# A change to a kernel

A Trainium2 kernel in raw Bass. Each change is traced through the code before it is run; then its result is given, and at the end why.

## The inputs

From the reference program:

~~~python
kernel_name = 'mk_adj_preln_d4_adj_r2_86c03c'
~~~

The reference program's inputs, by name, type and shape:

~~~text
x: float32 [4096, 64]
adj: float32 [4096, 4096]
L0_gnn_t: float32 [1]
L1_gnn_weight: float32 [64, 64]
L2_gnn_W: float32 [64, 64]
L2_gnn_b: float32 [64]
L3_gnn_W_gat: float32 [64, 64]
L3_gnn_a_gat: float32 [128, 1]
L3_gnn_w_ih_e: float32 [192, 128]
L3_gnn_w_hh_e: float32 [192, 64]
L3_gnn_b_ih_e: float32 [192]
L3_gnn_b_hh_e: float32 [192]
L3_gnn_w_ih_n: float32 [192, 64]
L3_gnn_w_hh_n: float32 [192, 64]
L3_gnn_b_ih_n: float32 [192]
L3_gnn_b_hh_n: float32 [192]
~~~

## The kernel

This version passes the check below. Parts that the changes do not touch are left out, as marked.

~~~python
from contextlib import ExitStack
import numpy as np
import concourse.bass as bass
from concourse import mybir
F32 = mybir.dt.float32
F32R = mybir.dt.float32r
BF16 = mybir.dt.bfloat16
ALU = mybir.AluOpType
ACT = mybir.ActivationFunctionType
AX_X = mybir.AxisListType.X
P = 128
EPS = 1e-5
F_CONST, B_CONST, R_CONST = 1.0, 0.1, 0.01
ALPHA = 0.2
NEG_INF = -9000000000000000.0
ABSENT = -3.0e38
def gnn_stack(nc, x, adj, bd1, w2s, b2, wgat_t2, a2, wih_n_t, b_in, we1, we2, haug, out):
    N, D = x.shape
    RT = N // P
    IT = 4
    BLK = IT * P
    NB = N // BLK
    NQ = 4
    QC = N // NQ
    NT = N // P
    NS = NT // 2
    SQ = NS // NQ
    G3 = 3 * D
    EV = G3 + 2
    GT = 4
    NG = NT // GT
    NSLOT = 4
    turned_dram = nc.dram_tensor("turned_adj", (NB, NG, P, GT * BLK), F32, kind="Internal").ap()
# ... lines 34 to 36 left out
    out_rows = out.rearrange("(b t p) d -> b p t d", t=IT, p=P)
    with ExitStack() as ctx:
        def sb(name, shape, dt=F32):
            return ctx.enter_context(nc.sbuf_tensor(name, shape, dt))
# ... lines 41 to 47 stand in the diff
        groups = spill[:].rearrange("p (g k n) -> p g k n", g=NSLOT, k=GT)
# ... lines 49 to 60 stand in the diff
        saved = sb("saved", [P, 4, BLK])
        diag_sq = sb("diag_sq", [P, IT, P])
        ident = sb("ident", [P, P])
        ones = sb("ones", [P, D])
        dN = sb("dN", [P, RT])
        b2_sb = sb("b2_sb", [P, D])
        b_in_sb = sb("b_in_sb", [P, D])
        bd1_sb = sb("bd1_sb", [P, 2 * D])
        w2s_sb = sb("w2s_sb", [P, D])
        wg_sb = sb("wg_sb", [D, 2 * D])
        a2_sb = sb("a2_sb", [D, 2])
        wn_sb = sb("wn_sb", [D, G3])
        we1_sb = sb("we1_sb", [P, EV])
        we2_sb = sb("we2_sb", [P, EV])
        haug_sb = sb("haug_sb", [D + 2, 512])
        v2_sb = sb("v2_sb", [P, G3])
# ... lines 77 to 81 left out
        hrow = sb("hrow", [P, IT, D])
        wrow = sb("wrow", [P, IT, D])
        sgn_blk = sb("sgn_blk", [P, IT, NQ])
        pos_blk = sb("pos_blk", [P, IT, NQ])
        sgn_n = sb("sgn_n", [P, RT])
        pos_n = sb("pos_n", [P, RT])
        junk_a = sb("junk_a", [P, QC], BF16)
        junk_v = sb("junk_v", [P, QC], BF16)
        dsign = sb("dsign", [P, 2, RT])
        cnt = sb("cnt", [P, RT, 3])
# ... lines 92 to 107 stand in the diff
        nat_loaded = [sem(f"nat_loaded{i}") for i in range(NQ)]
        ident_made = sem("ident_made")
        consts_made = sem("consts_made")
        prod_made = sem("prod_made")
# ... lines 112 to 114 left out
        step_used = sem("step_used")
        even_out = sem("even_out")
        odd_out = sem("odd_out")
        signs_done = sem("signs_done")
        above_done = sem("above_done")
        counts_taken = sem("counts_taken")
# ... lines 121 to 126 stand in the diff
        tail_ready = sem("tail_ready")
        rows_ready = sem("rows_ready")
        hT_made = sem("hT_made")
        hT_saved = sem("hT_saved")
# ... lines 131 to 133 left out
        v_ready = sem("v_ready")
        e_ready = sem("e_ready")
        p_ready = sem("p_ready")
        t_ready = sem("t_ready")
        g_ready = sem("g_ready")
        r_ready = sem("r_ready")
        pn_ready = sem("pn_ready")
        n_ready = sem("n_ready")
        out_ready = sem("out_ready")
        stored = sem("stored")
        below_counted = sem("below_counted")
        below_summed = sem("below_summed")
        any_below_ready = sem("any_below_ready")
        block = ctx.enter_context(nc.Block())
        def over_blocks(eng, body, last_apart):
            body(0, True, False)
            with eng.Fori(1, NB - 1 if last_apart else NB) as b:
                body(b, False, False)
            if last_apart:
                body(NB - 1, False, True)
        def either_way(eng, pass3):
            eng.wait_ge(any_below_ready, 1)
            some = eng.value_load(any_below[0:1, 0:1], min_val=0, max_val=1)
            with eng.If(some != 0):
# ... lines 158 to 163 stand in the diff
        def all_spilled(eng):
            for k in range(NSLOT):
                eng.wait_ge(spilled[k], 16 * (NG // NSLOT) * NB)
        @block.sync
        def _(sp):
            for g in range(RT // LG):
                sp.dma_start(X[:, g * LG:(g + 1) * LG, :], x_rows[:, g * LG:(g + 1) * LG, :]).then_inc(x_loaded[g], 16)
# ... lines 171 to 173 left out
            def spill_group(b, g):
                sp.wait_ge(even_out, b * NS + (g + 1) * GT // 2)
                sp.wait_ge(odd_out, b * NS + (g + 1) * GT // 2)
                sp.dma_start(turned_dram[b, g], spill[:, (g % NSLOT) * GT * BLK:(g % NSLOT + 1) * GT * BLK])\
# ... lines 178 to 183 left out
            with sp.Fori(1, NB) as b:
                for q in range(NQ):
                    spill_group(b - 1, 2 * q)
                    spill_group(b - 1, 2 * q + 1)
                    sp.wait_ge(turned, (b - 1) * NT + (q + 1) * 2 * SQ + 4)
# ... lines 189 to 193 left out
            sp.wait_ge(turned, NB * NT)
# ... lines 195 to 199 left out
            for p in (1, 2):
                if p == 2:
                    for q in range(NQ):
                        sp.wait_ge(step_used, (NB - 1) * NS + (q + 1) * SQ)
                        load_turned(0, q)
                with sp.Fori(1, NB) as b:
                    for q in range(NQ):
                        sp.wait_ge(step_used, ((p - 1) * NB + b - 1) * NS + (q + 1) * SQ)
                        load_turned(b, q)
        @block.gpsimd
        def _(pool):
            nc.gpsimd.memset(ident[:], 0.0)
            pool.drain()
            nc.gpsimd.affine_select(out=ident[:], in_=ident[:], compare_op=ALU.not_equal, fill=1.0, base=0,
                                    pattern=[[-1, P]], channel_multiplier=1).then_inc(ident_made, 1)
            with nc.allow_non_contiguous_dma(reason="the diagonal"):
                loads = [(w2s_sb, w2s), (wg_sb, wgat_t2), (a2_sb, a2), (wn_sb, wih_n_t),
                         (we1_sb, we1), (we2_sb, we2), (haug_sb, haug),
                         (b2_sb, b2.to_broadcast([P, D])), (b_in_sb, b_in.to_broadcast([P, D]))]
                for dst, src in loads:
                    pool.dma_start(dst[:, 0:src.shape[1]], src).then_inc(w_loaded, 16)
                diag = bass.AP(tensor=adj.tensor, offset=adj.offset, ap=[[N + 1, P], [P * (N + 1), RT], [1, 1]])
                pool.dma_start(dN[:].rearrange("p (t o) -> p t o", o=1), diag).then_inc(w_loaded, 16)
            with pool.Fori(0, NB) as b:
                pool.wait_ge(out_ready, b * IT + IT)
                pool.dma_start(out_rows[b], X[:, bass.ds(b * IT, IT), :]).then_inc(stored, 16)
# ... lines 226 to 228 left out
        def _(pe):
            def turn(b, s):
                if s % SQ == 0:
                    pe.wait_ge(nat_loaded[(s // SQ) % NQ], 16 * (b + s // NS + 1))
                for c in (2 * s, 2 * s + 1):
                    q, k = (c // (2 * SQ)) % NQ, c % (2 * SQ)
                    for it in range(IT):
                        ins = pe.transpose(PS[:, TURN + c % 2, it * P:(it + 1) * P],
# ... lines 237 to 261 stand in the diff
                    ins.then_inc(acc_full, 1)
            def tail12(p, b):
                pe.wait_ge(acc_saved, p * NB + b + 1)
# ... lines 265 to 294 stand in the diff
                    for s in range(NS):
                        if p == 0:
                            pe.wait_ge(even_out, b * NS + s + 1)
                            pe.wait_ge(odd_out, b * NS + s + 1)
                            if not (last and s == NS - 1):
                                turn(b, s + 1)
# ... lines 301 to 307 stand in the diff
                            pe.wait_ge(rows_ready, p * NB)
                        if p == 2:
                            pe.wait_ge(masked, b * NS + s + 1)
                        if not first and p == 1 and s == 8:
                            pe.wait_ge(rows_ready, NB + b)
                        products(p, b, s, below)
                        if not first and p < 2 and s == 2:
# ... lines 315 to 324 stand in the diff
            turn(0, 0)
# ... lines 326 to 336 stand in the diff
            turn_h3(NB - 1)
            pe.wait_ge(hT_saved, NB)
            def pass3(below):
                over_blocks(pe, pass_block(2, below), False)
                for it in range(IT):
                    tail3(NB - 1, it, below)
            either_way(pe, pass3)
        @block.scalar
        def _(act):
            def out_even(b, s):
                g, k = divmod(2 * s, GT)
                act.wait_ge(turned, b * NT + 2 * s + 1)
                if k == 0:
                    group_free(act, b, g)
                nc.scalar.copy(groups[:, g % NSLOT, k, :], PS[:, TURN, :]).then_inc(even_out, 1)
            def count_signs(b, s, first):
                q, it = s // SQ, s % SQ
                act.drain()
                if s == 0 and not first:
                    act.wait_ge(counts_taken, b)
                nc.scalar.activation(junk_a[:], nat[:, q, it, :], ACT.Sign,
                                     accum_out=sgn_blk[:, it, q:q + 1]).then_inc(signs_done, 1)
            def save(p, b):
                act.wait_ge(*((acc_full, b + 1) if p == 0 else (step_used, (b + 1) * NS)))
                nc.scalar.copy(saved[:, 0, :], PS[:, ACC_A, :]).then_inc(acc_saved, 1)
            def deviations(n_before, tiles):
                act.wait_ge(var_ready, n_before + 1)
                nc.scalar.activation(st[:, 3, 0:tiles], st[:, 2, 0:tiles], ACT.Sqrt, bias=eps_sb[:],
# ... lines 365 to 386 stand in the diff
                        if p == 0:
                            out_even(b, s)
                        if not first and s == 0 and p < 2:
                            save(p, b - 1)
                        if p == 0 and first and s // SQ + 1 < RT // LG and s % 2 == 0:
                            deviations(2 * (s // SQ + 1) + s % SQ // 2, LG)
                        if p == 0:
                            count_signs(b, s, first)
                        if not first and p < 2 and s == 5:
                            deviations(2 * (RT // LG) + p * NB + b - 1, IT)
                        if not first and p == 1 and s == 10:
# ... lines 398 to 412 stand in the diff
            act.wait_ge(consts_made, 1)
            for n in range(2):
                deviations(n, LG)
            over_blocks(act, pass_block(0), True)
            save(0, NB - 1)
            deviations(2 * (RT // LG) + NB - 1, IT)
            all_spilled(act)
            over_blocks(act, pass_block(1), False)
            save(1, NB - 1)
# ... lines 422 to 433 stand in the diff
                return col.rearrange("p (t o) -> p t o", o=1).to_broadcast([P, n, D])
            def norm_a(src, tiles):
                dve.tensor_reduce(st[:, 0, 0:tiles], src, AX_X, ALU.add)
                dve.drain()
                dve.tensor_scalar(st[:, 1, 0:tiles], st[:, 0, 0:tiles], 1.0 / D, None, ALU.mult)
                dve.drain()
                dve.tensor_tensor(xc[:, 0:tiles, :], src, wide(st[:, 1, 0:tiles], tiles), ALU.subtract)
                dve.drain()
                dve.tensor_tensor(sq[:, 0:tiles, :], xc[:, 0:tiles, :], xc[:, 0:tiles, :], ALU.mult)
                dve.drain()
                dve.tensor_reduce(st[:, 2, 0:tiles], sq[:, 0:tiles, :], AX_X, ALU.add).then_inc(var_ready, 1)
            def norm_b(dst, tiles, n_before):
                dve.wait_ge(std_ready, n_before + 1)
                dve.reciprocal(st[:, 4, 0:tiles], st[:, 3, 0:tiles])
                dve.drain()
                return dve.scalar_tensor_tensor(dst, xc[:, 0:tiles, :], 0.0, wide(st[:, 4, 0:tiles], tiles),
                                                ALU.max, ALU.mult)
            def out_odd(b, s):
                g, k = divmod(2 * s + 1, GT)
                dve.wait_ge(turned, b * NT + 2 * s + 2)
                if k == 1:
                    group_free(dve, b, g)
                dve.tensor_copy(groups[:, g % NSLOT, k, :], PS[:, TURN + 1, :]).then_inc(odd_out, 1)
            def count_above(b, s):
                q, it = s // SQ, s % SQ
                dve.drain()
                dve.tensor_scalar(junk_v[:], nat[:, q, it, :], 0.0, None, ALU.is_gt, ALU.add,
                                  accum_out=pos_blk[:, it, q:q + 1]).then_inc(above_done, 1)
            def take_counts(b):
                dve.drain()
                dve.wait_ge(signs_done, (b + 1) * NQ * IT)
                dve.tensor_reduce(sgn_n[:, bass.ds(b * IT, IT)], sgn_blk[:], AX_X, ALU.add)
                dve.tensor_reduce(pos_n[:, bass.ds(b * IT, IT)], pos_blk[:], AX_X, ALU.add).then_inc(counts_taken, 1)
# ... lines 467 to 481 stand in the diff
                norm_b(H2[:, bass.ds(b * IT, IT), :], IT, 2 * (RT // LG) + b).then_inc(rows_ready, 1)
# ... lines 483 to 489 stand in the diff
                dve.drain()
                norm_a(X[:, t, :], IT)
            def tail2_b(b):
                t = bass.ds(b * IT, IT)
                norm_b(hrow[:], IT, 2 * (RT // LG) + NB + b)
                dve.drain()
                dve.tensor_copy(H3[:, t, :], hrow[:])
                dve.tensor_copy(H3HL[:, t, 0:D], hrow[:])
# ... lines 498 to 516 stand in the diff
            def make_diag(b):
                dve.tensor_tensor(diag_sq[:], ident[:].rearrange("p (o q) -> p o q", o=1).to_broadcast([P, IT, P]),
                                  dN[:, bass.ds(b * IT, IT)].rearrange("p (t o) -> p t o", o=1).to_broadcast([P, IT, P]),
                                  ALU.mult).then_inc(diag_made, 1)
# ... lines 521 to 588 stand in the diff
                        if p == 0:
                            out_odd(b, s)
                        if p == 0 and first and (g := s // SQ + 1) < RT // LG:
                            if s % SQ == 0:
                                first_norm(g)
                            if s % SQ == 2:
                                second_norm(g)
                        if p == 0:
                            count_above(b, s)
                            if s == NS - 1:
                                take_counts(b)
                        if p < 2 and not first and s == 3:
                            (tail1_a, tail2_a)[p](b - 1)
                        if p < 2 and not first and s == 6:
                            (tail1_b, tail2_b)[p](b - 1)
# ... lines 604 to 621 stand in the diff
                                own_terms(b, below)
                return body
            def first_norm(g):
                t = slice(g * LG, (g + 1) * LG)
                dve.wait_ge(x_loaded[g], 16)
                norm_a(X[:, t, :], LG)
                norm_b(H01[:, t, 0:D], LG, 2 * g)
                dve.drain()
                dve.scalar_tensor_tensor(X[:, t, :], H01[:, t, 0:D], -B_CONST, X[:, t, :], ALU.mult, ALU.add)
            def second_norm(g):
                t = slice(g * LG, (g + 1) * LG)
                dve.drain()
                norm_a(X[:, t, :], LG)
                norm_b(H01[:, t, D:2 * D], LG, 2 * g + 1).then_inc(h_ready, 1)
            def take_products():
# ... lines 637 to 645 stand in the diff
                dve.tensor_scalar(dsign[:, 1, :], dN[:], 0.0, None, ALU.is_lt)
                dve.tensor_tensor(sgn_n[:], pos_n[:], sgn_n[:], ALU.subtract)
                dve.drain()
                dve.tensor_reduce(below_p[:], sgn_n[:], AX_X, ALU.add).then_inc(below_counted, 1)
                dve.tensor_tensor(cnt[:, :, 0], pos_n[:], dsign[:, 0, :], ALU.subtract)
                dve.tensor_tensor(cnt[:, :, 1], sgn_n[:], dsign[:, 1, :], ALU.subtract)
                dve.drain()
                dve.tensor_tensor(sgn_n[:], cnt[:, :, 0], cnt[:, :, 1], ALU.add)
                dve.tensor_scalar(pen[:], cnt[:, :, 0:2], 0.0, ABSENT, ALU.is_equal, ALU.mult)
# ... lines 655 to 661 stand in the diff
            dve.memset(V[:], NEG_INF).then_inc(consts_made, 1)
            first_norm(0)
            second_norm(0)
            over_blocks(dve, pass_block(0), True)
# ... lines 666 to 669 left out
            over_blocks(dve, pass_block(1), False)
            tail2_a(NB - 1)
            tail2_b(NB - 1)
# ... lines 673 to 686 stand in the diff
    from concourse.bass_utils import run_bass_kernel_spmd
    a = {k: np.asarray(v) for k, v in inputs.items()}
    D = a["x"].shape[1]
# ... lines 690 to 696 left out
    for base, k, cols in ((0, "e", "rzn"), (5 * D, "n", "rz")):
# ... lines 698 to 703 left out
        if "n" in cols:
# ... lines 705 to 724 left out
~~~

## The check

Each version is built for the chip and then run in the instruction-level simulator with its race detector on. The run must end, and the outputs must be finite and agree with the reference within bounds. A version can fail by a data race, a semaphore race, a deadlock, NaN or inf, wrong values, a read of memory that it has not written, or a refusal by the build. The simulator fills memory that was never written with NaN and refuses most reads of bytes that still belong to an earlier tile.

## Change 1, to the kernel above

~~~diff
--- before.py
+++ after.py
@@ -41,7 +41,11 @@
         def sem(name):
             return ctx.enter_context(nc.semaphore(name))
         PS = ctx.enter_context(nc.psum_tensor("PS", [P, 8, 512], F32))
-        TURN, ACC_A, ACC_P, ACC_M, ACC_N, TAIL_G, TAIL_U = 0, 2, 3, 4, 5, 6, 7
+        TURN, ACC_A, ACC_P, ACC_M, ACC_N, TAIL, TAIL2 = 0, 2, 3, 4, 5, 6, 7
+        G4 = PS[:, 4:8, :]
+        U4 = PS[:, 0:2, 0:2 * G3].rearrange("p b (h g) -> p b h g", h=2)
+        G1, U1 = PS[:, 6:7, :], PS[:, 0, :]
+        WIDE = 1
         nat = sb("nat", [P, NQ, IT, QC])
         chunk = nat[:].rearrange("p q t (k n) -> p q (t k) n", n=BLK)
         spill = sb("spill", [P, NSLOT * GT * BLK])
@@ -49,12 +53,14 @@
         H3T = spill[0:D, 0:N]
         low = spill[:, N:N + 4 * BLK].rearrange("p (k n) -> p k n", k=4)
         own = spill[:, N + 4 * BLK:N + 8 * BLK].rearrange("p (k n) -> p k n", k=4)
-        pos = sb("pos", [P, 4, BLK], F32R)
+        pos = sb("pos", [P, 8, BLK], F32R)
         neg = sb("neg", [P, 4, BLK], F32R)
         X = sb("X", [P, RT, D])
         H_buf = sb("H_buf", [P, RT * 2 * D])
         H01 = H_buf[:].rearrange("p (t d) -> p t d", t=RT)
         H3 = H_buf[:, 0:RT * D].rearrange("p (t d) -> p t d", t=RT)
+        RH, PN, NN, OO = (H_buf[:, RT * D + k * 2 * IT * D:RT * D + (k + 1) * 2 * IT * D]
+                          .rearrange("p (k t d) -> p k t d", k=2, t=IT) for k in range(4))
         H2 = sb("H2", [P, RT, D])
         H3HL = sb("H3HL", [P, RT, 2 * D], F32R)
         hT = sb("hT", [D + 2, BLK])
@@ -92,16 +98,13 @@
         pen = sb("pen", [P, RT, 2])
         below_p = sb("below_p", [P, 1])
         any_below = sb("any_below", [1, 1], mybir.dt.int32)
-        V = sb("V", [P, 3])
-        E = sb("E", [P, 3])
-        sm = sb("sm", [P, 8])
-        pr = sb("pr", [P, 2])
-        T1 = sb("T1", [P, G3])
-        TH = sb("TH", [P, 2, 2 * D])
-        RH = sb("RH", [P, 2, D])
-        PN = sb("PN", [P, 2, D])
-        NN = sb("NN", [P, 2, D])
-        OO = sb("OO", [P, 2, D])
+        V = sb("V", [P, IT, 3])
+        E = sb("E", [P, IT, 3])
+        sm = sb("sm", [P, 4, IT])
+        row_term = sb("row_term", [P, 2, IT])
+        pr = sb("pr", [P, IT, 2])
+        T1 = sb("T1", [P, IT, G3])
+        TH = sb("TH", [P, 2, IT, 2 * D])
         x_loaded = [sem(f"x_loaded{i}") for i in range(RT // LG)]
         bd1_loaded = sem("bd1_loaded")
         w_loaded = sem("w_loaded")
@@ -121,6 +124,7 @@
         masked = sem("masked")
         acc_full = sem("acc_full")
         acc_saved = sem("acc_saved")
+        sums_a = sem("sums_a")
         var_ready = sem("var_ready")
         std_ready = sem("std_ready")
         h_ready = sem("h_ready")
@@ -158,6 +162,8 @@
                 pass3(True)
             with eng.Else():
                 pass3(False)
+        def sums_saved(b, below):
+            return 2 * NB + b * (4 if below else 2)
         def group_free(eng, b, g):
             if not (isinstance(b, int) and b == 0 and g < NSLOT):
                 eng.wait_ge(spilled[g % NSLOT], 16 * (b * (NG // NSLOT) + g // NSLOT))
@@ -237,25 +243,26 @@
                                            nat[:, q, it, k * P:(k + 1) * P], ident[:])
                     ins.then_inc(turned, 1)
             def products(p, b, s, below):
-                for c in (2 * s, 2 * s + 1):
+                cs = (2 * s, 2 * s + 1)
+                for c in cs:
                     A = groups[:, (c // GT) % NSLOT, c % GT, :] if p == 0 else chunk[:, c // (2 * SQ), c % (2 * SQ), :]
-                    first, last = c == 0, c == NT - 1
                     if p == 0:
-                        ins = pe.matmul(PS[:, ACC_A, :], H01[:, c, :], A, start=first, stop=last)
+                        ins = pe.matmul(PS[:, ACC_A, :], H01[:, c, :], A, start=c == 0, stop=c == NT - 1)
                     else:
-                        h = (H2, H3)[p - 1][:, c, :]
                         half = slice(D * (c % 2), D * (c % 2) + D)
-                        ins = pe.matmul(PS[half, ACC_A, :], h, A, start=c < 2, stop=c >= NT - 2)
+                        ins = pe.matmul(PS[half, ACC_A, :], (H2, H3)[p - 1][:, c, :], A, start=c < 2, stop=c >= NT - 2)
                 if p == 2:
-                    for c in (2 * s, 2 * s + 1) if below else ():
+                    if s == NS - 1:
+                        ins.then_inc(sums_a, 1)
+                    for c in cs if below else ():
                         half = slice(D * (c % 2), D * (c % 2) + D)
                         pe.matmul(PS[half, ACC_N, :], H3[:, c, :], low[:, c % 4, :], start=c < 2, stop=c >= NT - 2)
-                    for c in (2 * s, 2 * s + 1):
-                        first, last = c == 0, c == NT - 1
-                        ins = pe.matmul(PS[:, ACC_P, :], H3HL[:, c, :], pos[:, c % 4, :], start=first, stop=last)
-                    for c in (2 * s, 2 * s + 1) if below else ():
-                        first, last = c == 0, c == NT - 1
-                        ins = pe.matmul(PS[:, ACC_M, :], H3HL[:, c, :], neg[:, c % 4, :], start=first, stop=last)
+                    if s == 0 and not (isinstance(b, int) and b == 0):
+                        pe.wait_ge(acc_saved, sums_saved(b, below))
+                    for c in cs:
+                        ins = pe.matmul(PS[:, ACC_P, :], H3HL[:, c, :], pos[:, c % 8, :], start=c == 0, stop=c == NT - 1)
+                    for c in cs if below else ():
+                        ins = pe.matmul(PS[:, ACC_M, :], H3HL[:, c, :], neg[:, c % 4, :], start=c == 0, stop=c == NT - 1)
                 if p > 0:
                     ins.then_inc(step_used, 1)
                 elif s == NS - 1:
@@ -265,30 +272,34 @@
                 for it in range(IT):
                     rows = saved[:, 0, it * P:(it + 1) * P]
                     w, n = ((bd1_sb, 2 * D), (w2s_sb, D))[p]
-                    ins = pe.matmul(PS[:, TAIL_G, it * n:(it + 1) * n], rows, w[:], start=True, stop=True)
+                    ins = pe.matmul(PS[:, TAIL, it * n:(it + 1) * n], rows, w[:], start=True, stop=True)
                 ins.then_inc(tail_ready, 1)
             def turn_h3(b):
                 for it in range(IT):
-                    ins = pe.transpose(PS[0:D, TAIL_U, it * P:(it + 1) * P], hrow[:, it, :], ident[:])
+                    ins = pe.transpose(PS[0:D, TAIL2, it * P:(it + 1) * P], hrow[:, it, :], ident[:])
                 ins.then_inc(hT_made, 1)
             def tail3(b, it, below):
                 cols = slice(it * P, (it + 1) * P)
                 if it == 0:
-                    pe.wait_ge(acc_saved, 2 * NB + b + 1)
+                    pe.wait_ge(acc_saved, sums_saved(b + 1, below))
                     pe.wait_ge(hT_block, b + 1)
-                else:
+                elif below:
                     pe.wait_ge(pn_ready, b * IT + it)
-                pe.matmul(PS[:, TAIL_G, :], hT[:, cols], haug_sb[:], start=True, stop=False, skip_group_check=True)
-                pe.matmul(PS[:, TAIL_G, D:D + EV], saved[:, 1, cols], we1_sb[:], start=False, stop=not below, skip_group_check=True)
+                G = G1[:, 0, :] if below else G4[:, it, :]
+                U = U1[:, 0:G3] if below else U4[:, it // 2, it % 2, :]
+                pe.matmul(G, hT[:, cols], haug_sb[:], start=True, stop=False, skip_group_check=True)
+                pe.matmul(G[:, D:D + EV], saved[:, 1, cols], we1_sb[:], start=False, stop=not below, skip_group_check=True)
                 if below:
-                    pe.matmul(PS[:, TAIL_G, D:D + EV], saved[:, 2, cols], we2_sb[:], start=False, stop=True, skip_group_check=True)
-                    pe.matmul(PS[:, TAIL_U, G3:2 * G3], saved[:, 3, cols], v2_sb[:], start=True, stop=True)
-                pe.matmul(PS[:, TAIL_U, 0:G3], saved[:, 0, cols], v2_sb[:], start=True, stop=True).then_inc(tail_ready, 1)
-            def widen_diag(b):
+                    pe.matmul(G[:, D:D + EV], saved[:, 2, cols], we2_sb[:], start=False, stop=True, skip_group_check=True)
+                    pe.matmul(U1[:, G3:2 * G3], saved[:, 3, cols], v2_sb[:], start=True, stop=True)
+                ins = pe.matmul(U, saved[:, 0, cols], v2_sb[:], start=True, stop=True)
+                if below or it == IT - 1:
+                    ins.then_inc(tail_ready, 1)
+            def widen_diag(b, below):
                 pe.wait_ge(diag_made, b + 1)
                 if not (isinstance(b, int) and b == 0):
-                    pe.wait_ge(pn_ready, b * IT)
-                pe.matmul(PS[0:D, TAIL_U, :], ones[:], diag_sq[:].rearrange("p t q -> p (t q)"),
+                    pe.wait_ge(pn_ready, b * (IT if below else 1))
+                pe.matmul(PS[0:D, WIDE, :], ones[:], diag_sq[:].rearrange("p t q -> p (t q)"),
                           start=True, stop=True).then_inc(diag_wide, 1)
             def pass_block(p, below=False):
                 def body(b, first, last):
@@ -301,7 +312,7 @@
                         elif s % SQ == 0:
                             pe.wait_ge(nat_loaded[s // SQ], 16 * (p * NB + b + 1))
                         if s == 0 and not first:
-                            pe.wait_ge(acc_saved, p * NB + b)
+                            pe.wait_ge(acc_saved, p * NB + b if p < 2 else sums_saved(b - 1, below) + (2 if below else 1))
                         if first and p == 0 and (2 * s) % LG == 0:
                             pe.wait_ge(h_ready, 2 * s // LG + 1)
                         if first and p > 0 and s == 0:
@@ -315,10 +326,10 @@
                             tail12(p, b - 1)
                         if not first and p == 1 and s == 8:
                             turn_h3(b - 1)
-                        if not first and p == 2 and s in (1, 4, 7, 10):
-                            tail3(b - 1, (s - 1) // 3, below)
-                        if p == 2 and s == 14:
-                            widen_diag(b)
+                        if not first and p == 2 and s in ((1, 4, 7, 10) if below else (1, 2, 3, 4)):
+                            tail3(b - 1, (s - 1) // (3 if below else 1), below)
+                        if p == 2 and s == NS - 2:
+                            widen_diag(b, below)
                 return body
             pe.wait_ge(ident_made, 1)
             pe.wait_ge(consts_made, 1)
@@ -326,11 +337,11 @@
             pe.wait_ge(bd1_loaded, 16)
             over_blocks(pe, pass_block(0), True)
             pe.wait_ge(w_loaded, 16 * N_LOADS)
-            pe.matmul(PS[:, TAIL_U, 0:2], wg_sb[:], a2_sb[:], start=True, stop=True)
-            pe.matmul(PS[:, TAIL_U, 2:2 + G3], wg_sb[:], wn_sb[:], start=True, stop=True).then_inc(prod_made, 1)
+            pe.matmul(PS[:, TAIL2, 0:2], wg_sb[:], a2_sb[:], start=True, stop=True)
+            pe.matmul(PS[:, TAIL2, 2:2 + G3], wg_sb[:], wn_sb[:], start=True, stop=True).then_inc(prod_made, 1)
             tail12(0, NB - 1)
             pe.wait_ge(below_counted, 1)
-            pe.matmul(PS[0:1, TAIL_U, 0:1], below_p[:], ones[:, 0:1], start=True, stop=True).then_inc(below_summed, 1)
+            pe.matmul(PS[0:1, TAIL2, 0:1], below_p[:], ones[:, 0:1], start=True, stop=True).then_inc(below_summed, 1)
             over_blocks(pe, pass_block(1), False)
             tail12(1, NB - 1)
             pe.wait_ge(rows_ready, 2 * NB)
@@ -365,22 +376,42 @@
                                      scale=1.0 / D).then_inc(std_ready, 1)
             def save_h3t(b):
                 act.wait_ge(hT_made, b + 1)
-                nc.scalar.copy(H3T[:, bass.ds(b * BLK, BLK)], PS[0:D, TAIL_U, :]).then_inc(hT_saved, 1)
+                nc.scalar.copy(H3T[:, bass.ds(b * BLK, BLK)], PS[0:D, TAIL2, :]).then_inc(hT_saved, 1)
             def fetch_hT(b):
                 nc.scalar.copy(hT[0:D, :], H3T[:, bass.ds(b * BLK, BLK)]).then_inc(hT_block, 1)
-            def a1(b, it):
-                act.wait_ge(v_ready, b * IT + it + 1)
-                nc.scalar.activation(E[:], V[:], ACT.Exp, bias=sm[:, 1:2])
-                nc.scalar.activation(TH[:, 0, :], PS[:, TAIL_G, D:3 * D], ACT.Tanh, scale=0.5).then_inc(e_ready, 1)
-            def a2_(b, it):
-                act.wait_ge(p_ready, b * IT + it + 1)
-                nc.scalar.activation(T1[:], PS[:, TAIL_U, 0:G3], ACT.Copy, scale=pr[:, 0:1]).then_inc(t_ready, 1)
-            def a3(b, it):
-                act.wait_ge(g_ready, b * IT + it + 1)
-                nc.scalar.activation(TH[:, 1, :], T1[:, 0:2 * D], ACT.Tanh, scale=0.5).then_inc(r_ready, 1)
-            def a4(b, it):
-                act.wait_ge(pn_ready, b * IT + it + 1)
-                nc.scalar.activation(NN[:], PN[:], ACT.Tanh).then_inc(n_ready, 1)
+            def a1(u, G, n):
+                act.wait_ge(v_ready, u + 1)
+                nc.scalar.activation(E[:, 0:n, :], V[:, 0:n, :], ACT.Exp)
+                nc.scalar.activation(TH[:, 0, 0:n, :], G[:, :, D:3 * D], ACT.Tanh, scale=0.5).then_inc(e_ready, 1)
+            def a2_(u, U, n):
+                act.wait_ge(p_ready, u + 1)
+                for k in range(n):
+                    src = U[:, 0:G3] if n == 1 else U[:, k // 2, k % 2, :]
+                    ins = nc.scalar.activation(T1[:, k, :], src, ACT.Copy, scale=pr[:, k, 0:1])
+                ins.then_inc(t_ready, 1)
+            def a3(u, n):
+                act.wait_ge(g_ready, u + 1)
+                nc.scalar.activation(TH[:, 1, 0:n, :], T1[:, 0:n, 0:2 * D], ACT.Tanh, scale=0.5).then_inc(r_ready, 1)
+            def a4(u, n):
+                act.wait_ge(pn_ready, u + 1)
+                nc.scalar.activation(NN[:, :, 0:n, :], PN[:, :, 0:n, :], ACT.Tanh).then_inc(n_ready, 1)
+            def tail3_step(b, s, below):
+                if below:
+                    t, k = divmod(s - 2, 3)
+                    if not 0 <= t < IT:
+                        return
+                    u, G, U, n = b * IT + t, G1, U1, 1
+                else:
+                    if s not in (6, 8, 10):
+                        return
+                    k, u, G, U, n = (s - 6) // 2, b, G4, U4, IT
+                if k == 0:
+                    a1(u, G, n)
+                if k == 1:
+                    a2_(u, U, n)
+                    a3(u, n)
+                if k == 2:
+                    a4(u, n)
             def pass_block(p, below=False):
                 def body(b, first, last):
                     for s in range(NS):
@@ -398,15 +429,7 @@
                             save_h3t(b - 1)
                         if p == 2:
                             if not first:
-                                t, k = divmod(s - 2, 3)
-                                if 0 <= t < IT:
-                                    if k == 0:
-                                        a1(b - 1, t)
-                                    if k == 1:
-                                        a2_(b - 1, t)
-                                        a3(b - 1, t)
-                                    if k == 2:
-                                        a4(b - 1, t)
+                                tail3_step(b - 1, s, below)
                             if s == NS - 2:
                                 fetch_hT(b)
                 return body
@@ -422,12 +445,11 @@
             deviations(2 * (RT // LG) + 2 * NB - 1, IT)
             save_h3t(NB - 1)
             act.drain()
-            over_blocks(act, pass_block(2), False)
-            for t in range(IT):
-                a1(NB - 1, t)
-                a2_(NB - 1, t)
-                a3(NB - 1, t)
-                a4(NB - 1, t)
+            def pass3(below):
+                over_blocks(act, pass_block(2, below), False)
+                for s in range(NS):
+                    tail3_step(NB - 1, s, below)
+            either_way(act, pass3)
         @block.vector
         def _(dve):
             def wide(col, n):
@@ -467,15 +489,15 @@
             def tail1_a(b):
                 t = bass.ds(b * IT, IT)
                 dve.wait_ge(tail_ready, b + 1)
-                Q = PS[:, TAIL_G, :].rearrange("p (t n) -> p t n", t=IT)
+                Q = PS[:, TAIL, :].rearrange("p (t n) -> p t n", t=IT)
                 dve.tensor_tensor(wrow[:], Q[:, :, 0:D], H01[:, t, 0:D], ALU.mult)
                 dve.tensor_tensor(X[:, t, :], X[:, t, :], Q[:, :, D:2 * D], ALU.add)
                 dve.drain()
-                dve.tensor_reduce(sm[:, 0:IT], wrow[:], AX_X, ALU.add)
-                dve.drain()
-                dve.tensor_scalar(sm[:, 4:4 + IT], sm[:, 0:IT], -R_CONST, F_CONST, ALU.mult, ALU.add)
-                dve.drain()
-                dve.tensor_tensor(X[:, t, :], X[:, t, :], wide(sm[:, 4:4 + IT], IT), ALU.add)
+                dve.tensor_reduce(row_term[:, 0, :], wrow[:], AX_X, ALU.add)
+                dve.drain()
+                dve.tensor_scalar(row_term[:, 1, :], row_term[:, 0, :], -R_CONST, F_CONST, ALU.mult, ALU.add)
+                dve.drain()
+                dve.tensor_tensor(X[:, t, :], X[:, t, :], wide(row_term[:, 1, :], IT), ALU.add)
                 dve.drain()
                 norm_a(X[:, t, :], IT)
             def tail1_b(b):
@@ -483,7 +505,7 @@
             def tail2_a(b):
                 t = bass.ds(b * IT, IT)
                 dve.wait_ge(tail_ready, NB + b + 1)
-                Q = PS[:, TAIL_G, 0:IT * D].rearrange("p (t n) -> p t n", t=IT)
+                Q = PS[:, TAIL, 0:IT * D].rearrange("p (t n) -> p t n", t=IT)
                 dve.tensor_tensor(X[:, t, :], X[:, t, :], b2_sb[:].rearrange("p (o d) -> p o d", o=1).to_broadcast([P, IT, D]), ALU.add)
                 dve.drain()
                 dve.tensor_tensor(X[:, t, :], X[:, t, :], Q, ALU.add)
@@ -498,19 +520,21 @@
                 dve.drain()
                 dve.tensor_tensor(H3HL[:, t, D:2 * D], hrow[:], H3HL[:, t, 0:D].bitcast(F32), ALU.subtract).then_inc(rows_ready, 1)
             def mask(b, s, below):
+                b, s = b + s // NS, s % NS
                 if s % SQ == 0:
                     dve.wait_ge(nat_loaded[s // SQ], 16 * (2 * NB + b + 1))
-                dve.wait_ge(step_used, NB * NS + b * NS + s - 1)
-                for c in (2 * s, 2 * s + 1):
+                dve.wait_ge(step_used, NB * NS + b * NS + s + 1 - (2 if below else 4))
+                cs = (2 * s, 2 * s + 1)
+                for c in cs:
                     A = chunk[:, c // (2 * SQ), c % (2 * SQ), :]
-                    ins = dve.tensor_scalar(pos[:, c % 4, :], A, 0.0, None, ALU.is_gt)
-                for c in (2 * s, 2 * s + 1) if below else ():
+                    ins = dve.tensor_scalar(pos[:, c % 8, :], A, 0.0, None, ALU.is_gt)
+                for c in cs if below else ():
                     A = chunk[:, c // (2 * SQ), c % (2 * SQ), :]
                     dve.tensor_scalar(neg[:, c % 4, :], A, 0.0, None, ALU.is_lt)
                     dve.tensor_scalar(low[:, c % 4, :], A, 0.0, None, ALU.min)
                 if below:
                     dve.drain()
-                for c in (2 * s, 2 * s + 1) if below else ():
+                for c in cs if below else ():
                     A = chunk[:, c // (2 * SQ), c % (2 * SQ), :]
                     ins = dve.tensor_scalar(A, A, 0.0, None, ALU.max)
                 ins.then_inc(masked, 1)
@@ -521,68 +545,91 @@
             def own_terms(b, below):
                 dve.wait_ge(diag_wide, b + 1)
                 dve.wait_ge(hT_block, b + 1)
-                W = PS[0:D, TAIL_U, :]
+                W = PS[0:D, WIDE, :]
                 for k, op in ((0, ALU.max), (1, ALU.is_gt), (2, ALU.is_lt), (3, ALU.min))[:4 if below else 2]:
                     dve.scalar_tensor_tensor(own[0:D, k, :], W, 0.0, hT[0:D, :], op, ALU.mult)
             def save3(b, below):
                 dve.drain()
-                dve.wait_ge(step_used, (NB + b + 1) * NS)
-                for k, bank in enumerate((ACC_A, ACC_P, ACC_M, ACC_N)[:4 if below else 2]):
-                    ins = dve.tensor_tensor(saved[:, k, :], PS[:, bank, :], own[:, k, :], ALU.subtract)
-                ins.then_inc(acc_saved, 1)
-            def d1(b, it):
-                t = b * IT + it
-                dve.wait_ge(tail_ready, 2 * NB + t + 1)
-                dve.tensor_scalar(V[:, 0:2], PS[:, TAIL_G, 4 * D:4 * D + 2], ALPHA, None, ALU.mult)
-                dve.drain()
-                dve.tensor_tensor(V[:, 0:2], V[:, 0:2], PS[:, TAIL_G, 4 * D:4 * D + 2], ALU.max)
-                dve.drain()
-                dve.tensor_tensor(V[:, 0:2], V[:, 0:2], pen[:, bass.ds(t, 1), :].rearrange("p o k -> p (o k)"), ALU.add)
-                dve.drain()
-                dve.tensor_reduce(sm[:, 0:1], V[:], AX_X, ALU.max)
-                dve.drain()
-                dve.tensor_scalar(sm[:, 1:2], sm[:, 0:1], -1.0, None, ALU.mult).then_inc(v_ready, 1)
-            def d2(b, it):
-                t = b * IT + it
-                dve.wait_ge(e_ready, t + 1)
-                dve.tensor_tensor(sm[:, 4:7], E[:], cnt[:, bass.ds(t, 1), :].rearrange("p o k -> p (o k)"), ALU.mult)
-                dve.drain()
-                dve.tensor_reduce(sm[:, 2:3], sm[:, 4:7], AX_X, ALU.add)
-                dve.drain()
-                dve.reciprocal(sm[:, 3:4], sm[:, 2:3])
-                dve.drain()
-                dve.tensor_scalar(pr[:], E[:, 0:2], sm[:, 3:4], None, ALU.mult).then_inc(p_ready, 1)
-            def d3(b, it, below):
-                t = b * IT + it
-                dve.wait_ge(t_ready, t + 1)
+                dve.wait_ge(sums_a, b + 1)
+                for n, (k, bank) in enumerate(((0, ACC_A), (3, ACC_N), (1, ACC_P), (2, ACC_M)) if below
+                                              else ((0, ACC_A), (1, ACC_P))):
+                    if n == 1:
+                        dve.wait_ge(step_used, (NB + b + 1) * NS)
+                    dve.tensor_tensor(saved[:, k, :], PS[:, bank, :], own[:, k, :], ALU.subtract).then_inc(acc_saved, 1)
+            def last_dim(ap, n, w):
+                return ap.rearrange("p (t o) -> p t o", o=1).to_broadcast([P, n, w])
+            def d1(u, t, G, n):
+                dve.wait_ge(tail_ready, 2 * NB + u + 1)
+                ev = G[:, :, 4 * D:4 * D + 2]
+                dve.tensor_scalar(V[:, 0:n, 0:2], ev, ALPHA, None, ALU.mult)
+                dve.drain()
+                dve.tensor_tensor(V[:, 0:n, 0:2], V[:, 0:n, 0:2], ev, ALU.max)
+                dve.drain()
+                dve.tensor_tensor(V[:, 0:n, 0:2], V[:, 0:n, 0:2], pen[:, t, :], ALU.add)
+                dve.memset(V[:, 0:n, 2:3], NEG_INF)
+                dve.drain()
+                dve.tensor_reduce(sm[:, 0, 0:n], V[:, 0:n, :], AX_X, ALU.max)
+                dve.drain()
+                dve.tensor_tensor(V[:, 0:n, :], V[:, 0:n, :], last_dim(sm[:, 0, 0:n], n, 3), ALU.subtract).then_inc(v_ready, 1)
+            def d2(u, t, n):
+                dve.wait_ge(e_ready, u + 1)
+                dve.tensor_tensor(V[:, 0:n, :], E[:, 0:n, :], cnt[:, t, :], ALU.mult)
+                dve.drain()
+                dve.tensor_reduce(sm[:, 1, 0:n], V[:, 0:n, :], AX_X, ALU.add)
+                dve.drain()
+                dve.reciprocal(sm[:, 2, 0:n], sm[:, 1, 0:n])
+                dve.drain()
+                dve.tensor_tensor(pr[:, 0:n, :], E[:, 0:n, 0:2], last_dim(sm[:, 2, 0:n], n, 2), ALU.mult).then_inc(p_ready, 1)
+            def d3(u, G, n, below):
+                dve.wait_ge(t_ready, u + 1)
                 if below:
-                    dve.scalar_tensor_tensor(T1[:], PS[:, TAIL_U, G3:2 * G3], pr[:, 1:2], T1[:], ALU.mult, ALU.add)
+                    dve.scalar_tensor_tensor(T1[:, 0, :], U1[:, G3:2 * G3], pr[:, 0, 1:2], T1[:, 0, :], ALU.mult, ALU.add)
                     dve.drain()
-                dve.tensor_tensor(T1[:, 0:2 * D], T1[:, 0:2 * D], PS[:, TAIL_G, 6 * D:8 * D], ALU.add)
-                dve.tensor_tensor(T1[:, 2 * D:G3], T1[:, 2 * D:G3], b_in_sb[:], ALU.add).then_inc(g_ready, 1)
-            def d4(b, it):
-                t = b * IT + it
-                dve.wait_ge(r_ready, t + 1)
-                hn = PS[:, TAIL_G, :].rearrange("p (k c) -> p k c", c=D)[:, 0:6:5, :]
-                dve.scalar_tensor_tensor(RH[:], TH[:, :, 0:D], 1.0, hn, ALU.add, ALU.mult)
-                dve.drain()
-                dve.scalar_tensor_tensor(PN[:, 1, :], RH[:, 1, :], 0.5, T1[:, 2 * D:G3], ALU.mult, ALU.add)
-                dve.scalar_tensor_tensor(PN[:, 0, :], RH[:, 0, :], 0.5, PS[:, TAIL_G, 3 * D:4 * D], ALU.mult, ALU.add)\
+                dve.tensor_tensor(T1[:, 0:n, 0:2 * D], T1[:, 0:n, 0:2 * D], G[:, :, 6 * D:8 * D], ALU.add).then_inc(g_ready, 1)
+                dve.tensor_tensor(T1[:, 0:n, 2 * D:G3], T1[:, 0:n, 2 * D:G3],
+                                  b_in_sb[:].rearrange("p (o d) -> p o d", o=1).to_broadcast([P, n, D]), ALU.add)
+            def d4(u, G, n):
+                dve.wait_ge(r_ready, u + 1)
+                for k, hn in ((0, G[:, :, 0:D]), (1, G[:, :, 5 * D:6 * D])):
+                    dve.scalar_tensor_tensor(RH[:, k, 0:n, :], TH[:, k, 0:n, 0:D], 1.0, hn, ALU.add, ALU.mult)
+                dve.drain()
+                dve.scalar_tensor_tensor(PN[:, 1, 0:n, :], RH[:, 1, 0:n, :], 0.5, T1[:, 0:n, 2 * D:G3], ALU.mult, ALU.add)
+                dve.scalar_tensor_tensor(PN[:, 0, 0:n, :], RH[:, 0, 0:n, :], 0.5, G[:, :, 3 * D:4 * D], ALU.mult, ALU.add)\
                     .then_inc(pn_ready, 1)
-            def d5(b, it):
-                t = b * IT + it
-                dve.wait_ge(n_ready, t + 1)
-                h = H3[:, bass.ds(t, 1), :].to_broadcast([P, 2, D])
-                xt = X[:, bass.ds(t, 1), :].rearrange("p o d -> p (o d)")
-                dve.tensor_tensor(OO[:], h, NN[:], ALU.subtract)
-                dve.drain()
-                dve.scalar_tensor_tensor(OO[:], TH[:, :, D:2 * D], 1.0, OO[:], ALU.add, ALU.mult)
-                dve.drain()
-                dve.scalar_tensor_tensor(OO[:], OO[:], 0.5, NN[:], ALU.mult, ALU.add)
-                dve.drain()
-                dve.tensor_tensor(RH[:, 0, :], OO[:, 0, :], OO[:, 1, :], ALU.add)
-                dve.drain()
-                dve.scalar_tensor_tensor(xt, RH[:, 0, :], dN[:, bass.ds(t, 1)], xt, ALU.mult, ALU.add).then_inc(out_ready, 1)
+            def d5(u, t, n):
+                dve.wait_ge(n_ready, u + 1)
+                for k in range(2):
+                    dve.tensor_tensor(OO[:, k, 0:n, :], H3[:, t, :], NN[:, k, 0:n, :], ALU.subtract)
+                dve.drain()
+                for k in range(2):
+                    dve.scalar_tensor_tensor(OO[:, k, 0:n, :], TH[:, k, 0:n, D:2 * D], 1.0, OO[:, k, 0:n, :], ALU.add, ALU.mult)
+                dve.drain()
+                for k in range(2):
+                    dve.scalar_tensor_tensor(OO[:, k, 0:n, :], OO[:, k, 0:n, :], 0.5, NN[:, k, 0:n, :], ALU.mult, ALU.add)
+                dve.drain()
+                dve.tensor_tensor(RH[:, 0, 0:n, :], OO[:, 0, 0:n, :], OO[:, 1, 0:n, :], ALU.add)
+                dve.drain()
+                dve.tensor_tensor(RH[:, 1, 0:n, :], RH[:, 0, 0:n, :], last_dim(dN[:, t], n, D), ALU.mult)
+                dve.drain()
+                dve.tensor_tensor(X[:, t, :], X[:, t, :], RH[:, 1, 0:n, :], ALU.add).then_inc(out_ready, 4 // n)
+            def tail3_step(b, s, below):
+                if below:
+                    it, k = divmod(s - 2, 3)
+                    if not 0 <= it < IT:
+                        return
+                    u, t, G, n = b * IT + it, bass.ds(b * IT + it, 1), G1, 1
+                else:
+                    if s not in (6, 8, 10):
+                        return
+                    k, u, t, G, n = (s - 6) // 2, b, bass.ds(b * IT, IT), G4, IT
+                if k == 0:
+                    d1(u, t, G, n)
+                if k == 1:
+                    d2(u, t, n)
+                    d3(u, G, n, below)
+                if k == 2:
+                    d4(u, G, n)
+                    d5(u, t, n)
             def pass_block(p, below=False):
                 def body(b, first, last):
                     for s in range(NS):
@@ -604,18 +651,14 @@
                         if p == 2:
                             if s == 0 and not first:
                                 save3(b - 1, below)
-                            mask(b, s, below)
+                            ahead = 0 if below else 2
+                            if first and s == 0:
+                                for k in range(ahead):
+                                    mask(b, k, below)
+                            if not (last and s + ahead >= NS):
+                                mask(b, s + ahead, below)
                             if not first:
-                                t, k = divmod(s - 2, 3)
-                                if 0 <= t < IT:
-                                    if k == 0:
-                                        d1(b - 1, t)
-                                    if k == 1:
-                                        d2(b - 1, t)
-                                        d3(b - 1, t, below)
-                                    if k == 2:
-                                        d4(b - 1, t)
-                                        d5(b - 1, t)
+                                tail3_step(b - 1, s, below)
                             if s == NS - 3:
                                 make_diag(b)
                             if s == NS - 1:
@@ -637,9 +680,9 @@
                 dve.wait_ge(w_loaded, 16 * N_LOADS)
                 dve.wait_ge(prod_made, 1)
                 for w, k in ((we1_sb, 0), (we2_sb, 1)):
-                    dve.tensor_copy(w[:, G3:G3 + 1], PS[:, TAIL_U, k:k + 1])
-                    dve.tensor_copy(w[:, G3 + 1:EV], PS[:, TAIL_U, 1 - k:2 - k])
-                dve.tensor_copy(v2_sb[:], PS[:, TAIL_U, 2:2 + G3])
+                    dve.tensor_copy(w[:, G3:G3 + 1], PS[:, TAIL2, k:k + 1])
+                    dve.tensor_copy(w[:, G3 + 1:EV], PS[:, TAIL2, 1 - k:2 - k])
+                dve.tensor_copy(v2_sb[:], PS[:, TAIL2, 2:2 + G3])
             def count_rows():
                 dve.drain()
                 dve.tensor_scalar(dsign[:, 0, :], dN[:], 0.0, None, ALU.is_gt)
@@ -655,7 +698,7 @@
                 dve.drain()
                 dve.tensor_scalar(cnt[:, :, 2], sgn_n[:], -1.0, float(N), ALU.mult, ALU.add)
                 dve.wait_ge(below_summed, 1)
-                dve.tensor_scalar(any_below[:], PS[0:1, TAIL_U, 0:1], 0.0, None, ALU.not_equal).then_inc(any_below_ready, 1)
+                dve.tensor_scalar(any_below[:], PS[0:1, TAIL2, 0:1], 0.0, None, ALU.not_equal).then_inc(any_below_ready, 1)
             dve.memset(eps_sb[:], EPS)
             dve.memset(ones[:], 1.0)
             dve.memset(hT[:], 1.0)
@@ -673,14 +716,10 @@
             all_spilled(dve)
             dve.memset(own, 0.0)
             def pass3(below):
-                over_blocks(dve, pass_block(2, below), False)
+                over_blocks(dve, pass_block(2, below), True)
                 save3(NB - 1, below)
-                for t in range(IT):
-                    d1(NB - 1, t)
-                    d2(NB - 1, t)
-                    d3(NB - 1, t, below)
-                    d4(NB - 1, t)
-                    d5(NB - 1, t)
+                for s in range(NS):
+                    tail3_step(NB - 1, s, below)
             either_way(dve, pass3)
 def kernel(**inputs):
     import concourse.bacc as bacc
~~~

### Trace

1. The hunks, in order.
- PSUM names: banks 6 and 7 become `TAIL`, `TAIL2`. `G4` is banks 4-7, `U4` banks 0-1, `G1` bank 6, `U1` bank 0, `WIDE` bank 1.
- SBUF: `pos` grows from 4 to 8 chunks; `RH, PN, NN, OO` move into the upper half of `H_buf`; `V`, `E`, `sm`, `pr`, `T1`, `TH` gain an `IT` axis; `row_term` is new.
- Semaphores: `sums_a` is new, and `sums_saved` gives `acc_saved` targets of 2 or 4 per block.
- PE: `products`, `tail3`, `widen_diag` and the step positions.
- ACT: `a1` to `a4` take width `n`; `tail3_step` and `either_way` are added.
- DVE: `tail1_a` scratch, `mask` running two steps ahead, the `save3` split, `d1` to `d5` with width `n`, the `out_ready` amount, and `last_apart` True.

2. Sizes. `haug_sb` has 512 columns and slices run to `8 * D`, so D=64 and G3=192. The old `s == 14` becoming `NS - 2` fits NS=16, hence NT=32, N=4096, NB=8, SQ=4, IT=4, BLK=512.

3. Space, bytes per partition. nat 65536, spill 32768, pos 16384, neg 8192, X 8192, H_buf 16384, H2 8192, H3HL 16384, hT 2048, saved 8192 and diag_sq 2048 give 184320. ident through v2 adds 7832, giving 192152. hrow and wrow 2048, sign tables 384, junk 4096, dsign/cnt/pen 896, and below_p/any_below 8 give 199584. The new V, E, sm, row_term and pr add 224, T1 3072, TH 4096: 206976. The omitted scratch (lines 77 to 81) with LG=8 is about 4260, so roughly 211236. The Trainium skill's SBUF page gives about 208 KiB usable, 212992. It appears to fit, though the omitted lines keep this short of exact.

4. The aliases. The upper half starts at element 2048, and four parts of 512 end at 4096, exactly `RT * 2 * D`. Is H01 still needed there? `tail1_a` reads H01 only for pass 0 tails, and PE reads it only in pass 0. RH is first written in pass 3, and H3 uses the lower 2048 only. No overlap.

5. `acc_saved`. Passes 0 and 1 give 16. Without below, `save3` gives 2 per block. Block 1 step 0 waits `sums_saved(0)+1` = 17, which is A saved; ACC_P waits `sums_saved(1)` = 18, both saved. Middle block b=4: 16+6+1=23, then 24. With below the order is A, N, P, M, and the waits are +2 (A, N) and +4. `sums_a` sits on the last ACC_A matmul, before ACC_N, but `save3` reads ACC_N only after `step_used`. Closed.

6. `mask` ahead. It waits for `NB*NS + b*NS + s - 3` without below. Step s=4 reuses the slots of s=0 (c 8, 9 mod 8) and waits 129, the count after pass 2 step 0. At s=14 of block 0, index 16 becomes block 1, step 0 and waits for nat quarter 0, which SP loads after step 3. The last block skips indices 16 and 17, since `last_apart` is True. PE's step 15 needs only a mask issued at DVE step 13, so no cycle forms.

7. Banks. Does `tail3` for tiles 2 and 3 overwrite bank 1 while `own_terms` reads WIDE? Tile 0 first waits for `save3`, which drains after `own_terms`. Does `widen_diag(b)` overwrite U4? It waits `pn_ready` at b, and block b-1's `d4` follows `a2_` through `t_ready`, `g_ready` and `r_ready`. G4 of the next block is behind that same wait in PE order. `start=True` on two U halves of a bank clears bits, not data, by the skill's PSUM page, and each half is a single matmul. In G, the haug matmul and its additions are adjacent in one bank. Closed.

8. `tail_ready`. The count is 16 before pass 3. Without below it is one per block, on it=3, and `d1` waits `16+u+1` with u=b. With below it is one per tile with u=b*4+t. Both match.

9. Softmax. `V[:, 0:n, 2:3]` is reset to NEG_INF on each `d1`, which matters because `d2` overwrites V. An absent entry is about -3e38; minus a maximum of at least -9e15 it stays finite, and its Exp is 0. E's reader waits `e_ready`, which is on the later ACT instruction. Closed.

10. `g_ready` now precedes the `b_in_sb` add. `a3` reads only columns 0:2D of T1, while the add writes 2D:G3. `d4` drains before it reads those. Closed. Each new DVE instruction has at most one PSUM tensor input.

11. `out_ready`. DVE now ends `d5` with
`.then_inc(out_ready, 4 // n)`; before, each tile incremented by 1, four per block. The consumer is unchanged:
`pool.wait_ge(out_ready, b * IT + IT)` in `pool.Fori(0, NB)`. It wants 4, 8, 12, ..., 32.
Does the new amount meet it? Without below, `n = IT = 4`, so `4 // 4 = 1`, once per block. Values after blocks 0..7 are 1, 2, ..., 8. Pool b=0 passes at 4 (after block 3), b=1 at 8 (after block 7), and b=2 waits for 12. No other printed line increments `out_ready`, so that wait never ends. The arithmetic is inverted: a step covering four tiles counts one.

12. The other branch: n=1, so `4 // 1 = 4` per tile, 16 per block. Pool b=0 passes at 4, after tile 0 only, and its DMA reads `X[:, 0:4, :]` while `d5` has yet to write tiles 1 to 3. Nothing orders them, so this branch gives a data race on X. Whether an engine increment of 4 is accepted by the builder is not shown; the Trainium skill lists compute increments as 1. The verdict does not rest on it.

13. Which branch runs depends on `any_below`, whether adj holds a negative entry. The input generator is not printed. The four-tile batching is built for the case without negatives, which suggests adjacency that is not negative. With it, Pool stops at b=2 with `out_ready` at 8; there is no early DMA before that, since each wait is met later than needed.

14. Weighing. Both branches fail at `out_ready`: too few increments without negatives, too many with them. On the likelier branch the hang is certain on every schedule. The forecast is a hang, with a data race on X as the alternative if negatives are drawn.

Verdict before the run: it deadlocks (chance of passing: 3 in 100).

### Result

The version deadlocked.

~~~text
DeadlockException: Deadlock detected!
simulate(): machine quiescent with 5 timeline(s) still parked — deadlock:
  The program has branches, so an instruction said to be still to come may never run.
  Core 0: PL is stuck at I-4624 (FusedRegOps, just before kernel.py:231): out_ready (Sem147) is 8 and must be >= 12. DVE I-3255 (TensorTensor, kernel.py:614) would have added 4, but DVE has gone past it and it hasn't run.
  Core 0: ACT is stuck at I-4589 (EventSemaphore, just after kernel.py:397): barrier_Pool_Activation_PE_DVE_SP_release (Sem97) is 0 and must be >= 1. PL I-4598 (EventSemaphore) would add 4, but comes 7 instructions after I-4624, where PL is stuck.
  Core 0: SP is stuck at I-4595 (EventSemaphore): barrier_Pool_Activation_PE_DVE_SP_release (Sem97) is 0 and must be >= 1. PL I-4598 (EventSemaphore) would add 4, but comes 7 instructions after I-4624, where PL is stuck.
  Core 0: DVE is stuck at I-4593 (EventSemaphore, just after kernel.py:614): barrier_Pool_Activation_PE_DVE_SP_release (Sem97) is 0 and must be >= 1. PL I-4598 (EventSemaphore) would add 4, but comes 7 instructions after I-4624, where PL is stuck.
  Core 0: PE is stuck at I-4591 (EventSemaphore, just after kernel.py:295): barrier_Pool_Activation_PE_DVE_SP_release (Sem97) is 0 and must be >= 1. PL I-4598 (EventSemaphore) would add 4, but comes 7 instructions after I-4624, where PL is stuck.
~~~

## Trying a fix

Step 11 found this fault. The message's PL is Pool, halted at `out_ready` 8 with 12 wanted, which is its third wait. The amount `4 // n` in `d5` is the line at fault. A repair can add one per tile, thus `n`, in both branches; step 12's race goes too.

~~~diff
--- before.py
+++ after.py
@@ -612,5 +612,5 @@
                 dve.tensor_tensor(RH[:, 1, 0:n, :], RH[:, 0, 0:n, :], last_dim(dN[:, t], n, D), ALU.mult)
                 dve.drain()
-                dve.tensor_tensor(X[:, t, :], X[:, t, :], RH[:, 1, 0:n, :], ALU.add).then_inc(out_ready, 4 // n)
+                dve.tensor_tensor(X[:, t, :], X[:, t, :], RH[:, 1, 0:n, :], ALU.add).then_inc(out_ready, n)
             def tail3_step(b, s, below):
                 if below:
~~~

With `n` the count grows by 4 per block in both branches, so Pool's waits for 4 to 32 are all met, each after the last write of its block of X. The builder already took an increment of 4 on a DVE instruction, as the message shows. No space or other count changes. The first run parked the other four engines only at the final barrier, so the remaining risk is wrong values, which the hang kept from being compared. Chance of passing: 90 in 100.

The patched version passed the check.

The patched version passed in the simulator, though it was not run on a chip, so Pool's eight waits are met and the outputs agree. The run took the branch without negatives; the other branch's add of 1 per tile, and with it the end of step 12's early store, follows from the code alone. The patch cures the fault, adds no wait and gives up nothing of the change. The run that passed shows no other fault in the branch that it took.

## Why change 1 failed

The rule comes from the code: when Pool waits for a block, the amounts added must equal the tiles finished, IT per block. Before the change each tile's last write to X added 1, so the count and the wait agreed in both branches. A chip would hang too, since the shortfall is plain arithmetic in the kernel and no schedule adds the missing 24.

The trace in hindsight. The forecast of a hang was right, and step 11 decided it. Step 13 chose the branch by a guess about inputs that are not printed; the stop at 8 bears it out, as four per tile would have passed 12. Step 3 rested on left-out scratch lines; since the program built, space is settled. The build also settles step 12's doubt about an increment of 4, and the patched version adds 4 as well. Step 12's second fault, an early store of X with negatives present, follows from the code but was not run.

To carry over. When per-tile steps are batched and a consumer's wait is left unchanged, multiply each branch's increment by its calls per block and compare the product with what the consumer expects per block.
